# Embedding lookups, pairwise feature dot products and a three-layer network's scores

A Trainium2 kernel in raw Bass, and a series of changes to it. Each change is traced through the code, then its result is given.

The kernel scores 512 samples in four tiles of 128. Thirteen small tables are looked up on TensorE by one-hot matmuls into the two `sums` banks, and the other thirteen are gathered by indirect DMAs from GpSimd and transposed through `rowsT`; both end in `featT`. TensorE then forms pairwise products in the four `gram` banks, ScalarE and VectorE copy and pack them, and a three-layer network follows, whose first two layers take fp32 operands split into high and low `fp32r` parts. At the start `gram` also carries id rows spread over all partitions, from which ScalarE builds `ids_rel` for the first three tables and VectorE the first `HEAD` one-hots. TensorE, ScalarE and VectorE walk one `SCHEDULE`, and counted semaphores order every buffer and PSUM bank between engines.

## The inputs

The reference program's inputs, by name, type and shape:

~~~text
r_dense: float32 [512, 128]
ids: int32 [512, 26]
tbl_0: float32 [1250, 128]
tbl_1: float32 [12500, 128]
tbl_2: float32 [125000, 128]
tbl_3: float32 [1000, 128]
tbl_4: float32 [1250, 128]
tbl_5: float32 [12500, 128]
tbl_6: float32 [1250, 128]
tbl_7: float32 [12500, 128]
tbl_8: float32 [1000, 128]
tbl_9: float32 [1000, 128]
tbl_10: float32 [12500, 128]
tbl_11: float32 [1000, 128]
tbl_12: float32 [12500, 128]
tbl_13: float32 [1000, 128]
tbl_14: float32 [1250, 128]
tbl_15: float32 [1250, 128]
tbl_16: float32 [1250, 128]
tbl_17: float32 [12500, 128]
tbl_18: float32 [1000, 128]
tbl_19: float32 [1250, 128]
tbl_20: float32 [12500, 128]
tbl_21: float32 [1250, 128]
tbl_22: float32 [1250, 128]
tbl_23: float32 [1250, 128]
tbl_24: float32 [12500, 128]
tbl_25: float32 [1250, 128]
W_top1: float32 [479, 512]
b_top1: float32 [512]
W_top2: float32 [512, 256]
b_top2: float32 [256]
W_top3: float32 [256, 1]
~~~

## The kernel

This version passes the check below.

~~~python
import numpy as np
import concourse.bass as bass
from concourse import mybir
from contextlib import ExitStack
P = 128
B = 512
D = 128
TILES = B // P
ROWS = [1250, 12500, 125000, 1000, 1250, 12500, 1250, 12500, 1000, 1000, 12500, 1000, 12500,
        1000, 1250, 1250, 1250, 12500, 1000, 1250, 12500, 1250, 1250, 1250, 12500, 1250]
TABLES = len(ROWS)
FEATURES = TABLES + 1
HIDDEN1, HIDDEN2 = 512, 256
N1 = HIDDEN1 // P
SELECT_PARTS = 125
SELECTED_COUNT = 13
SELECTED = sorted((f for f in range(TABLES) if ROWS[f] <= 1250), key=lambda f: ROWS[f])[:SELECTED_COUNT]
GATHERED = [f for f in range(TABLES) if f not in SELECTED]
PLACES = [ROWS[f] // SELECT_PARTS for f in SELECTED]
MAX_PLACES = max(PLACES)
CHUNK0 = [sum(PLACES[:k]) for k in range(SELECTED_COUNT + 1)]
ROW0_AT = {n: at for at, n in enumerate(sorted(set(PLACES)))}
GROUP = 4
GROUPS = -(-len(GATHERED) // GROUP)
SLOTS = 32
SLOT_FEATURE = [f + 1 for f in GATHERED] + [f + 1 for f in SELECTED] + [0]
DENSE_SLOT = FEATURES - 1
SELECT_SLOT0 = len(GATHERED)
MOVING = FEATURES - 1
FOUR = P // SLOTS
BATCH = 8
BATCHES = P // (BATCH * FOUR)
TWO = 2
PAIR_COLUMNS = TWO * MOVING
GRAM_BANKS = 4
assert BATCH * PAIR_COLUMNS <= 512
HALF = SLOTS // 2
WIDE = MOVING - HALF + 1
NARROW = HALF - 1
TAIL_COLUMNS = HALF - WIDE
BIAS_AT = WIDE * SLOTS
PACKED = 3 * P
assert BIAS_AT < PACKED and TAIL_COLUMNS * (TAIL_COLUMNS + 1) // 2 <= HALF
def packed_at(j):
    if j >= HALF:
        return SLOTS * (j - HALF)
    if j > TAIL_COLUMNS:
        w = HALF - j
        return SLOTS * w + HALF + w
    return HALF + j * (j - 1) // 2
PAIR_CHUNKS = PACKED // P
DENSE_CHUNK = PAIR_CHUNKS
CHUNKS1 = PAIR_CHUNKS + 1
WARM_UP_PRODUCTS = 3
HEAD = 2
ONEHOTS = 12
IDS_BUFFERS = 3
SPREAD_FIRST = 3
PART_BUFFERS = 3
AHEAD = 2
RAW_BUFFERS = 3
WEIGHT_LOADS = 3
W1_HALVES = 1, 0
WEIGHT_COLS = CHUNKS1 * HIDDEN1 // 2
LOADS = SELECTED_COUNT + WEIGHT_LOADS
ACT_SAMPLES = 2 * P
ROWS_BEHIND = 2
DIRECT = 3
PAIR_TILES = 2
LAST = TILES - 1
PAIRS = TILES // PAIR_TILES
SAMPLES = PAIR_TILES * P
BANKS1 = 2
BLOCKS = N1 // BANKS1
N2 = HIDDEN2 // P
assert BLOCKS * SAMPLES == 512 and N2 == 2
def raw_landed_at(n):
    return sum(32 if m < SELECTED_COUNT else 16 for m in range(n % RAW_BUFFERS, n + 1, RAW_BUFFERS))
def behind_pe(gather):
    return min(12 * gather // 5 - 12, CHUNK0[-1])
def schedule():
    order = [("keep_warm", WARM_UP_PRODUCTS), ("spread_ids", 0)]
    for k in range(SELECTED_COUNT):
        if k == 4:
            order.append(("dense_high", 0))
        order += [("select", k), ("rows", 1 if k >= ROWS_BEHIND else 0)]
    P0, P1, P2, P3 = ([("products", BATCHES * t + n) for n in range(BATCHES)] for t in range(TILES))
    row = ("rows", 1)
    order += [
        P0[0], ("weights_in", 0), ("dense_low", 0), row, P0[1], ("weights_in", 1), P0[2], row,
        P0[3], ("pack", 0), P1[0], P1[1], row,
        ("pack_act", 0), ("weights_in", 2), P1[2],
        P1[3], ("pack", 1), ("pairsT", 0),
        P2[0], ("pack_act", 1), P2[1], ("dense", 0), row, ("pairsT", 1),
        P2[2], ("layer1", 0), row,
        P2[3], ("pack", 2),
        P3[0], ("pack_act", 2), P3[1], ("dense", 1), ("pairsT", 2),
        P3[2], P3[3], ("pack", 3), ("pack_act", 3), ("layer2", 0),
        ("pairsT", 3), ("scores", 0), ("layer1", 1), ("layer2", 1), ("scores", 1),
    ]
    group = 0
    for step, n in order:
        if step == "rows":
            for group in range(group, group + n):
                yield step, group
            group += n > 0
        else:
            yield step, n
SCHEDULE = list(schedule())
assert [n for step, n in SCHEDULE if step == "rows"] == list(range(GROUPS * TILES))
def build(nc, idx, ids_by_table, dense_t, tables, w1, w2, b2, w3, out):
    fp32, fp32r, i32 = mybir.dt.float32, mybir.dt.float32r, mybir.dt.int32
    ALU, ACT = mybir.AluOpType, mybir.ActivationFunctionType
    with ExitStack() as ctx:
        def sb(name, shape, dt=fp32):
            return ctx.enter_context(nc.sbuf_tensor(name, shape, dt))
        def sem(name):
            return ctx.enter_context(nc.semaphore(name))
        idx_sb = sb("idx_sb", [P, TILES, TABLES], i32)
        ids_rel = sb("ids_rel", [P, IDS_BUFFERS, B])
        minus_row0 = sb("minus_row0", [P, len(ROW0_AT)])
        partition = sb("partition", [P, 1])
        identity = sb("identity", [P, P])
        raw = sb("raw", [P, RAW_BUFFERS, MAX_PLACES * D])
        table_h = sb("table_h", [P, PART_BUFFERS, MAX_PLACES, D], fp32r)
        table_l = sb("table_l", [P, PART_BUFFERS, MAX_PLACES, D], fp32r)
        onehot = sb("onehot", [P, ONEHOTS, B], fp32r)
        rows = sb("rows", [P, 2, len(GATHERED), D])
        featT = sb("featT", [P, TILES, P // FOUR, FOUR, SLOTS])
        denseT = sb("denseT", [P, B])
        dense_h = sb("dense_h", [P, B], fp32r)
        dense_l = sb("dense_l", [P, B], fp32r)
        products = sb("products", [P, 2, MOVING, SLOTS])
        ids_16 = sb("ids_16", [SELECTED_COUNT, B], mybir.dt.int16)
        ids_16_stored = nc.dram_tensor("ids_16_stored", (SELECTED_COUNT, B), mybir.dt.int16).ap()
        ids_all = sb("ids_all", [P, IDS_BUFFERS, B], mybir.dt.int16)
        ids_rows = sb("ids_rows", [SELECTED_COUNT, B], i32)
        ids_rows_r = sb("ids_rows_r", [P, B], fp32r)
        ones_at = sb("ones_at", [P, SELECTED_COUNT], fp32r)
        narrow = sb("narrow", [P, NARROW, SLOTS])
        packed = sb("packed", [P, 2, PACKED])
        pairs_h = sb("pairs_h", [P, PAIR_CHUNKS, SAMPLES], fp32r)
        pairs_l = sb("pairs_l", [P, PAIR_CHUNKS, SAMPLES], fp32r)
        w1_h = sb("w1_h", [P, CHUNKS1, HIDDEN1], fp32r)
        w1_l = sb("w1_l", [P, CHUNKS1, HIDDEN1], fp32r)
        w2_h, w2_l = (onehot[:, at:at + N1 // 2, :].rearrange("p c (u n) -> p (c u) n", n=HIDDEN2)
                      for at in (0, N1 // 2))
        h1T_h, h1T_l = (onehot[:, at:at + N1 // 2, :].rearrange("p c (u n) -> p (c u) n", n=SAMPLES)
                        for at in (N1, N1 + N1 // 2))
        b2_w3 = sb("b2_w3", [P, 2, N2])
        h2T = sb("h2T", [P, N2, SAMPLES])
        y_row = sb("y_row", [1, SAMPLES])
        y_col = sb("y_col", [P, PAIR_TILES])
        sums = ctx.enter_context(nc.psum_tensor("sums", [P, 2, 512], fp32))
        rowsT = ctx.enter_context(nc.psum_tensor("rowsT", [P, GROUP, P], fp32))
        mlpT = ctx.enter_context(nc.psum_tensor("mlpT", [P, 512], fp32))
        gram = ctx.enter_context(nc.psum_tensor("gram", [P, GRAM_BANKS, 512], fp32))
        idx_landed = sem("idx_landed")
        ids_rows_landed = sem("ids_rows_landed")
        ids_rows_zeroed = sem("ids_rows_zeroed")
        ids_rows_ready = sem("ids_rows_ready")
        ones_ready = sem("ones_ready")
        ids_16_ready = sem("ids_16_ready")
        ids_16_out = sem("ids_16_out")
        ids_landed = [sem(f"ids_landed{k}") for k in range(IDS_BUFFERS)]
        ids_spread = sem("ids_spread")
        first_places_landed = sem("first_places_landed")
        raw_landed = [sem(f"raw_landed{k}") for k in range(RAW_BUFFERS)]
        dense_landed = sem("dense_landed")
        b2_w3_landed = sem("b2_w3_landed")
        rows_landed = [sem(f"rows_landed{s}") for s in range(len(GATHERED))]
        identity_zeroed = sem("identity_zeroed")
        identity_ready = sem("identity_ready")
        partition_ready = sem("partition_ready")
        row0_ready = sem("row0_ready")
        ids_rel_done = sem("ids_rel_done")
        padding_set = sem("padding_set")
        packed_set = sem("packed_set")
        load_high = sem("load_high")
        load_low = sem("load_low")
        dense_copied = sem("dense_copied")
        dense_high = sem("dense_high")
        dense_low = sem("dense_low")
        onehot_built = sem("onehot_built")
        chunk_selected = sem("chunk_selected")
        last_copied_by_dve = sem("last_copied_by_dve")
        selected_copied = sem("selected_copied")
        rows_turned = sem("rows_turned")
        rows_copied = sem("rows_copied")
        products_done = sem("products_done")
        low_quadrants_copied = sem("low_quadrants_copied")
        high_quadrants_copied = sem("high_quadrants_copied")
        wide_turned = sem("wide_turned")
        narrow_turned = sem("narrow_turned")
        packed_by_dve = sem("packed_by_dve")
        packed_by_act = sem("packed_by_act")
        pairs_turned = sem("pairs_turned")
        pairs_high = sem("pairs_high")
        pairs_low = sem("pairs_low")
        h1_summed = sem("h1_summed")
        h1_high = sem("h1_high")
        h1_low = sem("h1_low")
        h2_summed = sem("h2_summed")
        h2_by_act = sem("h2_by_act")
        h2_by_dve = sem("h2_by_dve")
        y_summed = sem("y_summed")
        y_done = sem("y_done")
        stored = [sem(f"stored{t}") for t in range(PAIRS)]
        def slot_view(slot, samples=slice(0, B)):
            return featT[:, samples.start // P:samples.stop // P, :, :, slot].rearrange("p t g b -> p t b g")
        def by_sample(x):
            return x.rearrange("p (t b g) -> p t b g", b=FOUR, g=P // FOUR)
        def group_slots(m):
            return range(GROUP * (m % GROUPS), min(GROUP * (m % GROUPS) + GROUP, len(GATHERED)))
        def high_low(n):
            if n < SELECTED_COUNT:
                first = DIRECT if n == 0 else 0
                return [x[0:SELECT_PARTS, n % PART_BUFFERS, first:PLACES[n], :].rearrange("p r d -> p (r d)")
                        for x in (table_h, table_l)] + [SELECT_PARTS, first * D, PLACES[n] * D]
            n -= SELECTED_COUNT
            if n < 2:
                half = slice(W1_HALVES[n] * CHUNKS1 // 2, (W1_HALVES[n] + 1) * CHUNKS1 // 2)
                return [x[:, half, :].rearrange("p c n -> p (c n)") for x in (w1_h, w1_l)] + [P, 0, WEIGHT_COLS]
            return [x.rearrange("p c n -> p (c n)") for x in (w2_h, w2_l)] + [P, 0, N1 * HIDDEN2]
        def pairsT(t):
            bank = mlpT[:, 0:PACKED] if t < LAST else gram[:, 0, 0:PACKED]
            return bank.rearrange("p (c b) -> p c b", b=P)
        def pairs_of(x, t):
            return x[:, :, P * (t % PAIR_TILES):P * (t % PAIR_TILES + 1)]
        def hidden1(g):
            return [x[:, BLOCKS * g:BLOCKS * (g + 1), :].rearrange("p c b -> p (c b)") for x in (h1T_h, h1T_l)]
        def hidden2(o):
            return (rowsT[:, 0:SAMPLES // P, :].rearrange("p f b -> p (f b)"), mlpT[:, 0:SAMPLES])[o]
        score = rowsT[0:1, 0:SAMPLES // P, :].rearrange("p f b -> p (f b)")
        score_col = rowsT[:, 0, 0:PAIR_TILES]
        def table_parts(n, first=0, end=MAX_PLACES):
            cols = slice(first * D, min(end, PLACES[n]) * D)
            src = tables[SELECTED[n]].rearrange("(p r) d -> p (r d)", r=PLACES[n])
            return [(raw[lo:hi, n % RAW_BUFFERS, cols], src[lo:hi, cols]) for lo, hi in ((0, 112), (112, SELECT_PARTS))]
        block = ctx.enter_context(nc.Block())
        @block.sync
        def _(sp):
            sp.dma_start(ids_rows[:], ids_by_table).then_inc(ids_rows_landed, 16)
            for n in range(LOADS):
                buf = n % RAW_BUFFERS
                if n == AHEAD:
                    sp.wait_ge(ids_16_ready, 1)
                    sp.dma_start(ids_16_stored, ids_16[:]).then_inc(ids_16_out, 16)
                if SPREAD_FIRST <= n < SELECTED_COUNT:
                    if n == SPREAD_FIRST:
                        sp.wait_ge(ids_16_out, 16)
                    if n >= SPREAD_FIRST + IDS_BUFFERS:
                        sp.wait_ge(ids_rel_done, n - IDS_BUFFERS + 1)
                    sp.dma_start(ids_all[:, n % IDS_BUFFERS, :], ids_16_stored[n:n + 1, :].broadcast_to([P, B])
                                 ).then_inc(ids_landed[n % IDS_BUFFERS], 16)
                if n == 0:
                    for dst, src in table_parts(0, end=DIRECT):
                        sp.dma_start(dst, src).then_inc(first_places_landed, 16)
                    for dst, src in table_parts(0, first=DIRECT):
                        sp.dma_start(dst, src).then_inc(raw_landed[0], 16)
                    continue
                if n >= RAW_BUFFERS:
                    sp.wait_ge(load_low, n - RAW_BUFFERS + 1)
                if n == RAW_BUFFERS:
                    sp.wait_ge(chunk_selected, DIRECT)
                if n < SELECTED_COUNT:
                    for dst, src in table_parts(n):
                        sp.dma_start(dst, src).then_inc(raw_landed[buf], 16)
                elif n < SELECTED_COUNT + 2:
                    half = W1_HALVES[n - SELECTED_COUNT]
                    sp.dma_start(raw[:, buf, 0:WEIGHT_COLS], w1[:, WEIGHT_COLS * half:WEIGHT_COLS * (half + 1)]
                                 ).then_inc(raw_landed[buf], 16)
                else:
                    sp.dma_start(raw[:, buf, 0:N1 * HIDDEN2], w2).then_inc(raw_landed[buf], 16)
                if n == 3:
                    sp.dma_start(denseT[:], dense_t).then_inc(dense_landed, 16)
            for at, x in enumerate((b2, w3)):
                sp.dma_start(b2_w3[:, at, :], x.rearrange("o (c p) -> p (o c)", p=P), allow_slow_non_contiguous=True
                             ).then_inc(b2_w3_landed, 16)
            sp.wait_ge(y_done, 1)
            sp.dma_start(out[0:SAMPLES, :].rearrange("(t p) o -> p (t o)", p=P), y_col[:],
                         allow_slow_non_contiguous=True).then_inc(stored[0], 16)
            sp.wait_ge(y_done, 2)
            sp.dma_start(out[SAMPLES:B, :].rearrange("b o -> o b"), y_row[:]).then_inc(stored[1], 16)
            for n in range(PAIRS):
                sp.wait_ge(stored[n], 16)
        @block.gpsimd
        def _(pool):
            nc.gpsimd.iota(partition[:], pattern=[[1, 1]], base=0, channel_multiplier=1,
                           allow_small_or_imprecise_dtypes=True).then_inc(partition_ready, 1)
            nc.gpsimd.memset(identity[:], 0.0).then_inc(identity_zeroed, 1)
            pool.wait_ge(identity_zeroed, 1)
            nc.gpsimd.affine_select(out=identity[:], in_=identity[:], compare_op=ALU.not_equal, fill=1.0, base=0,
                                    pattern=[[-1, P]], channel_multiplier=1).then_inc(identity_ready, 1)
            pool.wait_ge(idx_landed, 16)
            for t in range(TILES):
                for s, f in enumerate(GATHERED):
                    if t >= 1:
                        pool.wait_ge(rows_landed[s], 16 * t)
                    if t >= 2:
                        pool.wait_ge(rows_turned, GROUPS * (t - 2) + s // GROUP + 1)
                    chunks = behind_pe(len(GATHERED) * t + s)
                    if chunks > 0:
                        pool.wait_ge(chunk_selected, chunks)
                    pool.indirect_dma_start(
                        rows[:, t % 2, s, :], None, tables[f],
                        bass.IndirectOffsetOnAxis(ap=idx_sb[:, t, f:f + 1], axis=0)).then_inc(rows_landed[s], 16)
        def copy_batch(copy, n, quadrants):
            t, batch = divmod(n, BATCHES)
            for b in quadrants:
                rows_of_b = slice(SLOTS * b, SLOTS * (b + 1))
                blocks = gram[rows_of_b, n % GRAM_BANKS, 0:BATCH * PAIR_COLUMNS].rearrange(
                    "p (g k) -> p g k", k=PAIR_COLUMNS)
                src = blocks[:, :, MOVING * (b % TWO):MOVING * (b % TWO + 1)].rearrange("p g j -> p j g")
                last = copy(products[rows_of_b, t % 2, :, BATCH * batch:BATCH * (batch + 1)], src)
            return last
        def pack_narrow(copy, t, columns):
            for j in columns:
                last = copy(packed[:, t % 2, packed_at(j):packed_at(j) + j], narrow[:, j - 1, 0:j])
            return last
        @block.scalar
        def _(act):
            def load_in(n):
                high, _, parts, first, cols = high_low(n)
                act.wait_ge(raw_landed[n % RAW_BUFFERS], raw_landed_at(n))
                if PART_BUFFERS <= n < SELECTED_COUNT:
                    act.wait_ge(chunk_selected, CHUNK0[n - PART_BUFFERS + 1])
                elif n == LOADS - 1:
                    act.wait_ge(chunk_selected, CHUNK0[-1])
                nc.scalar.copy(high, raw[0:parts, n % RAW_BUFFERS, first:cols]).then_inc(load_high, 1)
            def ids_in(k):
                buf, at = k % IDS_BUFFERS, ROW0_AT[PLACES[k]]
                if k < SPREAD_FIRST:
                    act.wait_ge(ids_spread, k + 2)
                    ids = gram[0:SELECT_PARTS, k, :]
                else:
                    act.wait_ge(ids_landed[buf], 16 * len(range(SPREAD_FIRST + (k - SPREAD_FIRST) % IDS_BUFFERS, k + 1,
                                                                IDS_BUFFERS)))
                    ids = ids_all[0:SELECT_PARTS, buf, :]
                if k >= IDS_BUFFERS:
                    act.wait_ge(onehot_built, CHUNK0[k - IDS_BUFFERS + 1])
                nc.scalar.activation(ids_rel[0:SELECT_PARTS, buf, :], ids, ACT.Identity,
                                     bias=minus_row0[0:SELECT_PARTS, at:at + 1]).then_inc(ids_rel_done, 1)
            act.dma_start(idx_sb[:], idx.rearrange("p (t f) -> p t f", t=TILES)).then_inc(idx_landed, 16)
            act.wait_ge(partition_ready, 1)
            for places, at in ROW0_AT.items():
                nc.scalar.activation(minus_row0[:, at:at + 1], partition[:], ACT.Identity,
                                     scale=-float(places)).then_inc(row0_ready, 1)
            act.wait_ge(row0_ready, len(ROW0_AT))
            for k in range(AHEAD):
                ids_in(k)
                load_in(k)
            for step, n in SCHEDULE:
                if step == "select":
                    if n + AHEAD < SELECTED_COUNT:
                        ids_in(n + AHEAD)
                        load_in(n + AHEAD)
                    act.wait_ge(chunk_selected, CHUNK0[n + 1])
                    samples = slice(0, B if n < SELECTED_COUNT - 1 else ACT_SAMPLES)
                    nc.scalar.copy(slot_view(SELECT_SLOT0 + n, samples), by_sample(sums[:, n % 2, samples])
                                   ).then_inc(selected_copied, 1)
                elif step == "dense_high":
                    act.wait_ge(dense_landed, 16)
                    nc.scalar.copy(dense_h[:], denseT[:]).then_inc(dense_high, 1)
                    nc.scalar.copy(slot_view(DENSE_SLOT), by_sample(denseT[:])).then_inc(dense_copied, 1)
                elif step == "weights_in":
                    load_in(SELECTED_COUNT + n)
                elif step == "rows":
                    slots = group_slots(n)
                    act.wait_ge(rows_turned, n + 1)
                    dst = featT[:, n // GROUPS, :, :, slots[0]:slots[-1] + 1]
                    nc.scalar.copy(dst.rearrange("p g b f -> p f b g"),
                                   rowsT[:, 0:len(slots), :].rearrange("p f (b g) -> p f b g", b=FOUR)
                                   ).then_inc(rows_copied, 1)
                elif step == "products":
                    act.wait_ge(products_done, n + 1)
                    if n // BATCHES >= 2:
                        act.wait_ge(narrow_turned, n // BATCHES - 1)
                    copy_batch(nc.scalar.copy, n, (0, 1)).then_inc(low_quadrants_copied, 1)
                elif step == "pack_act":
                    act.wait_ge(narrow_turned, n + 1)
                    act.wait_ge(wide_turned, n + 1)
                    pack_narrow(nc.scalar.copy, n, range(2, HALF, 2)).then_inc(packed_by_act, 1)
                elif step == "pairsT":
                    if n >= PAIR_TILES:
                        act.wait_ge(h1_summed, BANKS1 * (n // PAIR_TILES))
                    act.wait_ge(pairs_turned, n + 1)
                    nc.scalar.copy(pairs_of(pairs_h, n), pairsT(n)).then_inc(pairs_high, 1)
                elif step == "layer1":
                    for g in range(BANKS1):
                        act.wait_ge(h1_summed, BANKS1 * n + g + 1)
                        if n >= 1:
                            act.wait_ge(h2_summed, N2 * n)
                        nc.scalar.activation(hidden1(g)[0], sums[:, g, :], ACT.Relu).then_inc(h1_high, 1)
                elif step == "layer2":
                    if n == 0:
                        act.wait_ge(b2_w3_landed, 32)
                    else:
                        act.wait_ge(y_summed, n)
                    act.wait_ge(h2_summed, N2 * n + 1)
                    nc.scalar.activation(h2T[:, 0, :], hidden2(0), ACT.Relu, bias=b2_w3[:, 0, 0:1]).then_inc(h2_by_act, 1)
                elif step == "scores":
                    act.wait_ge(y_summed, n + 1)
                    nc.scalar.copy(*((y_col[:], score_col) if n == 0 else (y_row[:], score))).then_inc(y_done, 1)
        @block.vector
        def _(dve):
            def load_in(n):
                high, low, parts, first, cols = high_low(n)
                if PART_BUFFERS <= n < SELECTED_COUNT:
                    dve.wait_ge(chunk_selected, CHUNK0[n - PART_BUFFERS + 1])
                elif n == LOADS - 1:
                    dve.wait_ge(chunk_selected, CHUNK0[-1])
                dve.wait_ge(load_high, n + 1)
                nc.vector.tensor_tensor(low, raw[0:parts, n % RAW_BUFFERS, first:cols], high.bitcast(fp32),
                                        ALU.subtract).then_inc(load_low, 1)
            def build_onehots(k, places):
                for c in places:
                    n = CHUNK0[k] + c
                    if n >= ONEHOTS:
                        dve.wait_ge(chunk_selected, n - ONEHOTS + 1)
                    nc.vector.tensor_scalar(onehot[0:SELECT_PARTS, n % ONEHOTS, :],
                                            ids_rel[0:SELECT_PARTS, k % IDS_BUFFERS, :], float(c), None,
                                            ALU.is_equal).then_inc(onehot_built, 1)
            nc.vector.memset(packed[:, :, BIAS_AT:], 0.0).then_inc(packed_set, 1)
            dve.wait_ge(packed_set, 1)
            nc.vector.memset(packed[:, :, BIAS_AT:BIAS_AT + 1], 1.0).then_inc(packed_set, 1)
            nc.vector.memset(ids_rows_r[:].bitcast(fp32), 0.0).then_inc(ids_rows_zeroed, 1)
            dve.wait_ge(identity_ready, 1)
            nc.vector.tensor_copy(ones_at[:], identity[:, 0:SELECTED_COUNT]).then_inc(ones_ready, 1)
            dve.wait_ge(ids_rows_zeroed, 1)
            dve.wait_ge(ids_rows_landed, 16)
            nc.vector.tensor_copy(ids_rows_r[0:SELECTED_COUNT, :], ids_rows[:]).then_inc(ids_rows_ready, 1)
            nc.vector.tensor_copy(ids_16[:], ids_rows[:]).then_inc(ids_16_ready, 1)
            for step, n in SCHEDULE:
                if step == "select":
                    if n == 0:
                        dve.wait_ge(ids_spread, 1)
                        dve.wait_ge(row0_ready, len(ROW0_AT))
                        at = ROW0_AT[PLACES[0]]
                        for c in range(HEAD):
                            nc.vector.tensor_scalar(onehot[0:SELECT_PARTS, c, :], gram[0:SELECT_PARTS, SPREAD_FIRST, :],
                                                    minus_row0[0:SELECT_PARTS, at:at + 1], float(c), ALU.add,
                                                    ALU.is_equal).then_inc(onehot_built, 1)
                    dve.wait_ge(ids_rel_done, n + 1)
                    middle = PLACES[n] // 2
                    build_onehots(n, range(HEAD if n == 0 else 0, middle))
                    if n == 0:
                        load_in(0)
                        build_onehots(n, range(middle, PLACES[n]))
                    if n + 1 < SELECTED_COUNT:
                        load_in(n + 1)
                    if n >= 1:
                        build_onehots(n, range(middle, PLACES[n]))
                    if n == SELECTED_COUNT - 1:
                        nc.vector.memset(featT[:].rearrange("p t g b s -> p (t g b) s")[:, :, FEATURES:SLOTS], 0.0
                                         ).then_inc(padding_set, 1)
                        dve.wait_ge(selected_copied, SELECTED_COUNT)
                        samples = slice(ACT_SAMPLES, B)
                        nc.vector.tensor_copy(slot_view(SELECT_SLOT0 + n, samples), by_sample(sums[:, n % 2, samples])
                                              ).then_inc(last_copied_by_dve, 1)
                elif step == "dense_low":
                    dve.wait_ge(dense_high, 1)
                    nc.vector.tensor_tensor(dense_l[:], denseT[:], dense_h[:].bitcast(fp32),
                                            ALU.subtract).then_inc(dense_low, 1)
                elif step == "weights_in":
                    load_in(SELECTED_COUNT + n)
                elif step == "products":
                    dve.wait_ge(products_done, n + 1)
                    if n // BATCHES >= 2:
                        dve.wait_ge(narrow_turned, n // BATCHES - 1)
                    copy_batch(nc.vector.tensor_copy, n, (2, 3)).then_inc(high_quadrants_copied, 1)
                elif step == "pack":
                    dve.wait_ge(low_quadrants_copied, BATCHES * (n + 1))
                    dve.wait_ge(high_quadrants_copied, BATCHES * (n + 1))
                    if n >= 2:
                        dve.wait_ge(pairs_turned, n - 1)
                    nc.vector.transpose(packed[:, n % 2, 0:BIAS_AT],
                                        products[:, n % 2, HALF - 1:, :].rearrange("p j g -> p (j g)")
                                        ).then_inc(wide_turned, 1)
                    if n >= 1:
                        dve.wait_ge(packed_by_act, n)
                        dve.wait_ge(packed_by_dve, n)
                    nc.vector.transpose(narrow[:].rearrange("p j i -> p (j i)"),
                                        products[:, n % 2, 0:HALF - 1, :].rearrange("p j g -> p (j g)")
                                        ).then_inc(narrow_turned, 1)
                    dve.wait_ge(wide_turned, n + 1)
                    dve.wait_ge(narrow_turned, n + 1)
                    pack_narrow(nc.vector.tensor_copy, n, range(1, HALF, 2)).then_inc(packed_by_dve, 1)
                elif step == "pairsT":
                    dve.wait_ge(pairs_high, n + 1)
                    nc.vector.tensor_tensor(pairs_of(pairs_l, n), pairsT(n), pairs_of(pairs_h, n).bitcast(fp32),
                                            ALU.subtract).then_inc(pairs_low, 1)
                elif step == "layer1":
                    for g in range(BANKS1):
                        high, low = hidden1(g)
                        dve.wait_ge(h1_high, BANKS1 * n + g + 1)
                        nc.vector.scalar_tensor_tensor(low, sums[:, g, :], 0.0, high.bitcast(fp32),
                                                       ALU.max, ALU.subtract).then_inc(h1_low, 1)
                elif step == "layer2":
                    if n == 0:
                        dve.wait_ge(b2_w3_landed, 32)
                    else:
                        dve.wait_ge(y_summed, n)
                    dve.wait_ge(h2_summed, N2 * n + 2)
                    nc.vector.tensor_scalar(h2T[:, 1, :], hidden2(1), b2_w3[:, 0, 1:2], 0.0, ALU.add, ALU.max
                                            ).then_inc(h2_by_dve, 1)
        @block.tensor
        def _(pe):
            def layer1_block(u):
                return sums[:, u // BLOCKS, SAMPLES * (u % BLOCKS):SAMPLES * (u % BLOCKS + 1)]
            def spread(table, bank):
                nc.tensor.matmul(gram[:, bank, :], ones_at[:, table:table + 1].broadcast_to([P, P]),
                                 ids_rows_r[:], start=True, stop=True).then_inc(ids_spread, 1)
            groups_turned = layers2_done = pairs_begun = 0
            for step, n in SCHEDULE:
                if step == "keep_warm":
                    pe.wait_ge(identity_ready, 1)
                    for _ in range(n):
                        nc.tensor.matmul(rowsT[:, 0, :], identity[:], identity[:], start=True, stop=True)
                elif step == "spread_ids":
                    pe.wait_ge(ones_ready, 1)
                    pe.wait_ge(ids_rows_ready, 1)
                    for bank in (SPREAD_FIRST, 0):
                        spread(0, bank)
                elif step == "select":
                    if n >= 1:
                        pe.wait_ge(load_low, n + 1)
                    if n >= 2:
                        pe.wait_ge(selected_copied, n - 1)
                    for c in range(PLACES[n]):
                        m = CHUNK0[n] + c
                        dst, hot = sums[:, n % 2, :], onehot[0:SELECT_PARTS, m % ONEHOTS, :]
                        if m == 0:
                            pe.wait_ge(first_places_landed, 32)
                        if m == DIRECT:
                            pe.wait_ge(load_low, 1)
                        if 1 <= m < SPREAD_FIRST:
                            spread(m, m)
                        pe.wait_ge(onehot_built, m + 1)
                        if m < DIRECT:
                            nc.tensor.matmul(dst, raw[0:SELECT_PARTS, 0, D * c:D * (c + 1)], hot.bitcast(fp32),
                                             start=(c == 0), stop=False).then_inc(chunk_selected, 1)
                        else:
                            nc.tensor.matmul(dst, table_h[0:SELECT_PARTS, n % PART_BUFFERS, c, :], hot,
                                             start=(c == 0), stop=False)
                            nc.tensor.matmul(dst, table_l[0:SELECT_PARTS, n % PART_BUFFERS, c, :], hot,
                                             start=False, stop=(c == PLACES[n] - 1)).then_inc(chunk_selected, 1)
                elif step == "rows":
                    t = n // GROUPS
                    if n == 0:
                        pe.wait_ge(identity_ready, 1)
                    else:
                        pe.wait_ge(rows_copied, n)
                    for i, s in enumerate(group_slots(n)):
                        pe.wait_ge(rows_landed[s], 16 * (t + 1))
                        last = nc.tensor.transpose(rowsT[:, i, :], rows[:, t % 2, s, :], identity[:])
                    last.then_inc(rows_turned, 1)
                    groups_turned = n + 1
                elif step == "products":
                    t, batch = divmod(n, BATCHES)
                    if n == 0:
                        pe.wait_ge(selected_copied, SELECTED_COUNT)
                        pe.wait_ge(dense_copied, 1)
                        pe.wait_ge(padding_set, 1)
                        pe.wait_ge(ids_rel_done, SELECTED_COUNT)
                    if n == BATCHES * ACT_SAMPLES // P:
                        pe.wait_ge(last_copied_by_dve, 1)
                    if batch == 0:
                        pe.wait_ge(rows_copied, GROUPS * (t + 1))
                    if n >= GRAM_BANKS:
                        pe.wait_ge(low_quadrants_copied, n - GRAM_BANKS + 1)
                        pe.wait_ge(high_quadrants_copied, n - GRAM_BANKS + 1)
                    for m in range(BATCH):
                        for half in range(FOUR // TWO):
                            two = featT[:, t, BATCH * batch + m, TWO * half:TWO * (half + 1)]
                            dst = gram[TWO * SLOTS * half:TWO * SLOTS * (half + 1), n % GRAM_BANKS,
                                       PAIR_COLUMNS * m:PAIR_COLUMNS * (m + 1)]
                            last = nc.tensor.matmul(
                                dst.rearrange("p (b j) -> p b j", b=TWO),
                                two.rearrange("p b s -> p (b s)"), two[:, :, 1:FEATURES], start=True, stop=True)
                    last.then_inc(products_done, 1)
                elif step == "dense":
                    if n == 0:
                        pe.wait_ge(dense_low, 1)
                        pe.wait_ge(selected_copied, SELECTED_COUNT)
                        pe.wait_ge(last_copied_by_dve, 1)
                        pe.wait_ge(load_low, SELECTED_COUNT + 1)
                    else:
                        pe.wait_ge(h1_low, BANKS1 * n)
                    d_h, d_l = (x[:, SAMPLES * n:SAMPLES * (n + 1)] for x in (dense_h, dense_l))
                    for u in range(N1):
                        w_h, w_l = (x[:, DENSE_CHUNK, P * u:P * (u + 1)] for x in (w1_h, w1_l))
                        for part, (left, right) in enumerate(((w_h, d_h), (w_l, d_h), (w_h, d_l))):
                            nc.tensor.matmul(layer1_block(u), left, right, start=(part == 0 and u % BLOCKS == 0),
                                             stop=False)
                elif step == "pairsT":
                    pe.wait_ge(packed_by_dve, n + 1)
                    pe.wait_ge(packed_by_act, n + 1)
                    if n == 0:
                        pe.wait_ge(packed_set, 2)
                    else:
                        pe.wait_ge(pairs_low, n)
                    if layers2_done >= 1 and n < LAST:
                        pe.wait_ge(h2_by_dve, layers2_done)
                    for c in range(PAIR_CHUNKS):
                        last = nc.tensor.transpose(pairsT(n)[:, c, :], packed[:, n % 2, P * c:P * (c + 1)], identity[:])
                    last.then_inc(pairs_turned, 1)
                    pairs_begun = n + 1
                elif step == "layer1":
                    if n == 0:
                        pe.wait_ge(load_low, SELECTED_COUNT + 2)
                    pe.wait_ge(pairs_high, PAIR_TILES * (n + 1))
                    for g in range(BANKS1):
                        blocks = range(BLOCKS * g, BLOCKS * (g + 1))
                        for u in blocks:
                            for c in range(PAIR_CHUNKS):
                                for w in (w1_h, w1_l):
                                    nc.tensor.matmul(layer1_block(u), w[:, c, P * u:P * (u + 1)], pairs_h[:, c, :],
                                                     start=False, stop=False)
                        pe.wait_ge(pairs_low, PAIR_TILES * (n + 1))
                        for u in blocks:
                            for c in range(PAIR_CHUNKS):
                                last = nc.tensor.matmul(layer1_block(u), w1_h[:, c, P * u:P * (u + 1)], pairs_l[:, c, :],
                                                        start=False,
                                                        stop=(u == blocks[-1] and c == PAIR_CHUNKS - 1))
                        last.then_inc(h1_summed, 1)
                elif step == "layer2":
                    if n == 0:
                        pe.wait_ge(load_low, LOADS)
                        pe.wait_ge(rows_copied, GROUPS * TILES)
                    else:
                        pe.wait_ge(y_done, n)
                    pe.wait_ge(pairs_low, pairs_begun)
                    for g in range(BANKS1):
                        units = range(BLOCKS * g, BLOCKS * (g + 1))
                        for o in range(N2):
                            pe.wait_ge(h1_high, BANKS1 * n + g + 1)
                            for u in units:
                                for w in (w2_h, w2_l):
                                    nc.tensor.matmul(hidden2(o), w[:, u, P * o:P * (o + 1)], h1T_h[:, u, :],
                                                     start=(u == 0 and w is w2_h), stop=False)
                            if g == BANKS1 - 1:
                                pe.wait_ge(h1_low, BANKS1 * (n + 1))
                                for u in range(N1):
                                    last = nc.tensor.matmul(hidden2(o), w2_h[:, u, P * o:P * (o + 1)], h1T_l[:, u, :],
                                                            start=False, stop=(u == N1 - 1))
                                last.then_inc(h2_summed, 1)
                    layers2_done = n + 1
                elif step == "scores":
                    if n == 0:
                        pe.wait_ge(b2_w3_landed, 32)
                    pe.wait_ge(h2_by_act, n + 1)
                    if n == 0:
                        pe.wait_ge(h2_by_dve, 1)
                        for o in range(N2):
                            for t in range(PAIR_TILES):
                                last = nc.tensor.matmul(score_col[:, t:t + 1], h2T[:, o, P * t:P * (t + 1)],
                                                        b2_w3[:, 1, o:o + 1], start=(o == 0 and t == 0),
                                                        stop=(o == N2 - 1 and t == PAIR_TILES - 1))
                        last.then_inc(y_summed, 1)
                    else:
                        nc.tensor.matmul(score, b2_w3[:, 1, 0:1], h2T[:, 0, :], start=True, stop=False)
                        pe.wait_ge(h2_by_dve, n + 1)
                        nc.tensor.matmul(score, b2_w3[:, 1, 1:2], h2T[:, 1, :], start=False, stop=True
                                         ).then_inc(y_summed, 1)
def pair_row(a, b):
    return a * (FEATURES - 1) - a * (a - 1) // 2 + (b - a - 1)
def arrange_w1(w, b):
    arranged = np.zeros((CHUNKS1 * P, HIDDEN1), w.dtype)
    for j in range(1, FEATURES):
        for i in range(j):
            arranged[packed_at(j) + i] = w[pair_row(*sorted((SLOT_FEATURE[i], SLOT_FEATURE[j])))]
    arranged[BIAS_AT] = b
    arranged[DENSE_CHUNK * P:] = w[FEATURES * (FEATURES - 1) // 2:]
    return arranged.reshape(CHUNKS1, P, HIDDEN1).transpose(1, 0, 2).reshape(P, CHUNKS1 * HIDDEN1)
def kernel(**inputs):
    import concourse.bacc as bacc
    from concourse.bass_utils import run_bass_kernel_spmd
    ids, dense = np.asarray(inputs["ids"]), np.asarray(inputs["r_dense"])
    w2 = np.asarray(inputs["W_top2"])
    host = {
        "idx": ids.reshape(TILES, P, TABLES).transpose(1, 0, 2).reshape(P, TILES * TABLES),
        "ids_by_table": ids.T[SELECTED],
        "dense_t": dense.T,
        **{f"tbl_{f}": np.asarray(inputs[f"tbl_{f}"]) for f in range(TABLES)},
        "w1": arrange_w1(np.asarray(inputs["W_top1"]), np.asarray(inputs["b_top1"])),
        "w2": w2.reshape(N1, P, HIDDEN2).transpose(1, 0, 2).reshape(P, N1 * HIDDEN2),
        "b2": np.asarray(inputs["b_top2"]).reshape(1, HIDDEN2),
        "w3": np.asarray(inputs["W_top3"]).reshape(1, HIDDEN2),
    }
    host = {name: np.ascontiguousarray(a) for name, a in host.items()}
    nc = bacc.Bacc("TRN2", target_bir_lowering=False, num_devices=1)
    aps = {name: nc.dram_tensor(name, a.shape, mybir.dt.from_np(a.dtype), kind="ExternalInput").ap()
           for name, a in host.items()}
    out = nc.dram_tensor("y_out", (B, 1), mybir.dt.float32, kind="ExternalOutput").ap()
    build(nc, aps["idx"], aps["ids_by_table"], aps["dense_t"], [aps[f"tbl_{f}"] for f in range(TABLES)],
          aps["w1"], aps["w2"], aps["b2"], aps["w3"], out)
    return run_bass_kernel_spmd(nc, [host], core_ids=[0]).results[0]["y_out"]
~~~

## The check

Each version is built for the chip and then run in the instruction-level simulator with its race detector on. The run must end, and the outputs must be finite and agree with the reference within bounds. A version can fail by a data race (a PSUM bank conflict among them), a semaphore race, a deadlock, NaN or inf, wrong values, a read of memory that it has not written, or a refusal by the build. The simulator fills memory that was never written with NaN and refuses most reads of bytes that still belong to an earlier tile.

## Change 1, to the kernel above

~~~diff
--- before.py
+++ after.py
@@ -13,7 +13,7 @@
 HIDDEN1, HIDDEN2 = 512, 256
 N1 = HIDDEN1 // P
 SELECT_PARTS = 125
-SELECTED_COUNT = 13
+SELECTED_COUNT = 12
 SELECTED = sorted((f for f in range(TABLES) if ROWS[f] <= 1250), key=lambda f: ROWS[f])[:SELECTED_COUNT]
 GATHERED = [f for f in range(TABLES) if f not in SELECTED]
 PLACES = [ROWS[f] // SELECT_PARTS for f in SELECTED]
@@ -79,7 +79,7 @@
 def behind_pe(gather):
     return min(12 * gather // 5 - 12, CHUNK0[-1])
 def schedule():
-    order = [("keep_warm", WARM_UP_PRODUCTS), ("spread_ids", 0)]
+    order = [("keep_warm", WARM_UP_PRODUCTS)] + [("spread_ids", k) for k in range(SPREAD_FIRST)]
     for k in range(SELECTED_COUNT):
         if k == 4:
             order.append(("dense_high", 0))
@@ -91,8 +91,8 @@
         P0[3], ("pack", 0), P1[0], P1[1], row,
         ("pack_act", 0), ("weights_in", 2), P1[2],
         P1[3], ("pack", 1), ("pairsT", 0),
-        P2[0], ("pack_act", 1), P2[1], ("dense", 0), row, ("pairsT", 1),
-        P2[2], ("layer1", 0), row,
+        P2[0], ("pack_act", 1), row, P2[1], ("dense", 0), ("pairsT", 1),
+        P2[2], row, ("layer1", 0), row,
         P2[3], ("pack", 2),
         P3[0], ("pack_act", 2), P3[1], ("dense", 1), ("pairsT", 2),
         P3[2], P3[3], ("pack", 3), ("pack_act", 3), ("layer2", 0),
@@ -331,7 +331,7 @@
             def ids_in(k):
                 buf, at = k % IDS_BUFFERS, ROW0_AT[PLACES[k]]
                 if k < SPREAD_FIRST:
-                    act.wait_ge(ids_spread, k + 2)
+                    act.wait_ge(ids_spread, k + 1)
                     ids = gram[0:SELECT_PARTS, k, :]
                 else:
                     act.wait_ge(ids_landed[buf], 16 * len(range(SPREAD_FIRST + (k - SPREAD_FIRST) % IDS_BUFFERS, k + 1,
@@ -438,7 +438,7 @@
                         dve.wait_ge(row0_ready, len(ROW0_AT))
                         at = ROW0_AT[PLACES[0]]
                         for c in range(HEAD):
-                            nc.vector.tensor_scalar(onehot[0:SELECT_PARTS, c, :], gram[0:SELECT_PARTS, SPREAD_FIRST, :],
+                            nc.vector.tensor_scalar(onehot[0:SELECT_PARTS, c, :], gram[0:SELECT_PARTS, 0, :],
                                                     minus_row0[0:SELECT_PARTS, at:at + 1], float(c), ALU.add,
                                                     ALU.is_equal).then_inc(onehot_built, 1)
                     dve.wait_ge(ids_rel_done, n + 1)
@@ -454,7 +454,7 @@
                     if n == SELECTED_COUNT - 1:
                         nc.vector.memset(featT[:].rearrange("p t g b s -> p (t g b) s")[:, :, FEATURES:SLOTS], 0.0
                                          ).then_inc(padding_set, 1)
-                        dve.wait_ge(selected_copied, SELECTED_COUNT)
+                        dve.wait_ge(chunk_selected, CHUNK0[-1])
                         samples = slice(ACT_SAMPLES, B)
                         nc.vector.tensor_copy(slot_view(SELECT_SLOT0 + n, samples), by_sample(sums[:, n % 2, samples])
                                               ).then_inc(last_copied_by_dve, 1)
@@ -508,9 +508,6 @@
         def _(pe):
             def layer1_block(u):
                 return sums[:, u // BLOCKS, SAMPLES * (u % BLOCKS):SAMPLES * (u % BLOCKS + 1)]
-            def spread(table, bank):
-                nc.tensor.matmul(gram[:, bank, :], ones_at[:, table:table + 1].broadcast_to([P, P]),
-                                 ids_rows_r[:], start=True, stop=True).then_inc(ids_spread, 1)
             groups_turned = layers2_done = pairs_begun = 0
             for step, n in SCHEDULE:
                 if step == "keep_warm":
@@ -518,10 +515,11 @@
                     for _ in range(n):
                         nc.tensor.matmul(rowsT[:, 0, :], identity[:], identity[:], start=True, stop=True)
                 elif step == "spread_ids":
-                    pe.wait_ge(ones_ready, 1)
-                    pe.wait_ge(ids_rows_ready, 1)
-                    for bank in (SPREAD_FIRST, 0):
-                        spread(0, bank)
+                    if n == 0:
+                        pe.wait_ge(ones_ready, 1)
+                        pe.wait_ge(ids_rows_ready, 1)
+                    nc.tensor.matmul(gram[:, n, :], ones_at[:, n:n + 1].broadcast_to([P, P]),
+                                     ids_rows_r[:], start=True, stop=True).then_inc(ids_spread, 1)
                 elif step == "select":
                     if n >= 1:
                         pe.wait_ge(load_low, n + 1)
@@ -534,8 +532,6 @@
                             pe.wait_ge(first_places_landed, 32)
                         if m == DIRECT:
                             pe.wait_ge(load_low, 1)
-                        if 1 <= m < SPREAD_FIRST:
-                            spread(m, m)
                         pe.wait_ge(onehot_built, m + 1)
                         if m < DIRECT:
                             nc.tensor.matmul(dst, raw[0:SELECT_PARTS, 0, D * c:D * (c + 1)], hot.bitcast(fp32),
~~~

This change selects twelve tables instead of thirteen, spreads each of the first three id rows once, moves row steps, and makes VectorE's last copy wait on `chunk_selected`. Two things are to be checked: whether `ids_in(0)` and the `HEAD` one-hots can both safely read `gram` bank 0 under their `ids_spread` waits, and whether ScalarE and VectorE can both safely read the last table's `sums` bank.

PE issues three spreads, into `gram` banks 0, 1 and 2, and each raises `ids_spread` by one, so count 1 stands for bank 0. ScalarE's `ids_in(0)` waits for `k + 1`, which is 1, and reads bank 0. VectorE waits for `ids_spread` 1 and `row0_ready` 2, then reads `gram[0:SELECT_PARTS, 0, :]` for each of two one-hots.

Both reads follow the write, but no line orders one against the other. `row0_ready` is raised by activations ahead of `ids_in(0)`, and VectorE's wait on `ids_rel_done` stands behind the one-hots. The Trainium skill, page "PSUM — Partial Sum Buffer", says that two engines on one bank and quadrant collide even when both only read. Both read partitions 0 to 124 of bank 0, so they race.

For the last table, n = 11, both engines wait for `chunk_selected` 108 and read `sums` bank 1, ScalarE columns 0 to 255 and VectorE 256 to 511. That is a second collision of the same kind, met later because it stands at the last select step.

Verdict: it fails with a data race.

Result: the version failed with a data race.

~~~text
PsumBankConflict: PSUM bank conflict (core 0): DVE READ(gram) and the earlier Activation READ(gram) both use PSUM bank 4, partitions 0-31, and nothing orders them: the earlier instruction is Activation instruction #4 and engine DVE is only synchronized with Activation instructions through #3. Two engines may not access one 2048-byte PSUM bank within the same 32-partition quadrant at the same time, reads included and whether or not their bytes overlap (here partitions 0-124 on Activation and 0-124 on DVE): the bank is one single-ported RAM per partition and the hardware does not arbitrate. On trn2 the NEFF runs to completion and NRT reports TRAINIUM_NC_ERROR_TYPE_PSUM_COLLISION (NRT_EXEC_COMPLETED_WITH_ERR, code 1004), a colliding read can return corrupted data and a colliding Activation or DVE write is mostly dropped; measured for every pairing of a PE write, an Activation read or write and a DVE read or write in one block, clean across quadrants and across banks. Order the two with a semaphore wait, or put them on different banks. (neuron-cc's scheduler fences such pairs, in a pass concourse does not run; Tile serializes the accesses to each PSUM bank.)
[cut]
~~~

## Change 2, to the kernel above

~~~diff
--- before.py
+++ after.py
@@ -13,7 +13,7 @@
 HIDDEN1, HIDDEN2 = 512, 256
 N1 = HIDDEN1 // P
 SELECT_PARTS = 125
-SELECTED_COUNT = 13
+SELECTED_COUNT = 12
 SELECTED = sorted((f for f in range(TABLES) if ROWS[f] <= 1250), key=lambda f: ROWS[f])[:SELECTED_COUNT]
 GATHERED = [f for f in range(TABLES) if f not in SELECTED]
 PLACES = [ROWS[f] // SELECT_PARTS for f in SELECTED]
@@ -79,7 +79,7 @@
 def behind_pe(gather):
     return min(12 * gather // 5 - 12, CHUNK0[-1])
 def schedule():
-    order = [("keep_warm", WARM_UP_PRODUCTS), ("spread_ids", 0)]
+    order = [("keep_warm", WARM_UP_PRODUCTS)] + [("spread_ids", k) for k in range(SPREAD_FIRST)]
     for k in range(SELECTED_COUNT):
         if k == 4:
             order.append(("dense_high", 0))
@@ -91,8 +91,8 @@
         P0[3], ("pack", 0), P1[0], P1[1], row,
         ("pack_act", 0), ("weights_in", 2), P1[2],
         P1[3], ("pack", 1), ("pairsT", 0),
-        P2[0], ("pack_act", 1), P2[1], ("dense", 0), row, ("pairsT", 1),
-        P2[2], ("layer1", 0), row,
+        P2[0], ("pack_act", 1), row, P2[1], ("dense", 0), ("pairsT", 1),
+        P2[2], row, ("layer1", 0), row,
         P2[3], ("pack", 2),
         P3[0], ("pack_act", 2), P3[1], ("dense", 1), ("pairsT", 2),
         P3[2], P3[3], ("pack", 3), ("pack_act", 3), ("layer2", 0),
@@ -508,9 +508,6 @@
         def _(pe):
             def layer1_block(u):
                 return sums[:, u // BLOCKS, SAMPLES * (u % BLOCKS):SAMPLES * (u % BLOCKS + 1)]
-            def spread(table, bank):
-                nc.tensor.matmul(gram[:, bank, :], ones_at[:, table:table + 1].broadcast_to([P, P]),
-                                 ids_rows_r[:], start=True, stop=True).then_inc(ids_spread, 1)
             groups_turned = layers2_done = pairs_begun = 0
             for step, n in SCHEDULE:
                 if step == "keep_warm":
@@ -518,10 +515,11 @@
                     for _ in range(n):
                         nc.tensor.matmul(rowsT[:, 0, :], identity[:], identity[:], start=True, stop=True)
                 elif step == "spread_ids":
-                    pe.wait_ge(ones_ready, 1)
-                    pe.wait_ge(ids_rows_ready, 1)
-                    for bank in (SPREAD_FIRST, 0):
-                        spread(0, bank)
+                    if n == 0:
+                        pe.wait_ge(ones_ready, 1)
+                        pe.wait_ge(ids_rows_ready, 1)
+                    nc.tensor.matmul(gram[:, n, :], ones_at[:, n:n + 1].broadcast_to([P, P]),
+                                     ids_rows_r[:], start=True, stop=True).then_inc(ids_spread, 1)
                 elif step == "select":
                     if n >= 1:
                         pe.wait_ge(load_low, n + 1)
@@ -534,8 +532,6 @@
                             pe.wait_ge(first_places_landed, 32)
                         if m == DIRECT:
                             pe.wait_ge(load_low, 1)
-                        if 1 <= m < SPREAD_FIRST:
-                            spread(m, m)
                         pe.wait_ge(onehot_built, m + 1)
                         if m < DIRECT:
                             nc.tensor.matmul(dst, raw[0:SELECT_PARTS, 0, D * c:D * (c + 1)], hot.bitcast(fp32),
~~~

This change selects twelve tables instead of thirteen, moves row steps, and spreads the first three id rows up front, one matmul each into `gram` banks 0 to 2. Two things are to be checked: whether `ids_spread` reaches every count that `ids_in` waits for, and whether the `gram` bank that the `HEAD` one-hots read has been written with table 0's ids by then.

`spread_ids` runs for n = 0, 1 and 2 with one matmul each, and the spreads inside `select` are removed, so `ids_spread` ends at 3. ScalarE still waits with `act.wait_ge(ids_spread, k + 2)`, for 2, 3 and 4. The count 4 never comes, so `ids_in(2)`, reached at the first select step, would wait for ever. That is one fault, but a stall shows only when every engine has run as far as it can.

VectorE's `HEAD` one-hots still read `gram[0:SELECT_PARTS, SPREAD_FIRST, :]`, which is bank 3. Their waits are `ids_spread` 1, met by the matmul into bank 0, and `row0_ready` 2, met by activations ahead of every `ids_in`.

The three spreads write banks 0 to 2 only. The first matmul into bank 3 belongs to `products` step 3, behind all twelve select steps on PE. The one-hots therefore read unwritten PSUM, and they get there without `ids_in(2)`, so this fault is met before the stall. On a chip they would compare leftover bytes with row numbers.

Verdict: it reads memory that it has not written, or goes out of bounds.

Result: the version read memory that it had not written, or went out of bounds.

~~~text
RuntimeError: Attempt to read data for psum tensor gram (id: 4) accessed memory that's uninitialized
~~~

## Change 3, to the kernel above

~~~diff
--- before.py
+++ after.py
@@ -13,7 +13,7 @@
 HIDDEN1, HIDDEN2 = 512, 256
 N1 = HIDDEN1 // P
 SELECT_PARTS = 125
-SELECTED_COUNT = 13
+SELECTED_COUNT = 12
 SELECTED = sorted((f for f in range(TABLES) if ROWS[f] <= 1250), key=lambda f: ROWS[f])[:SELECTED_COUNT]
 GATHERED = [f for f in range(TABLES) if f not in SELECTED]
 PLACES = [ROWS[f] // SELECT_PARTS for f in SELECTED]
@@ -79,7 +79,7 @@
 def behind_pe(gather):
     return min(12 * gather // 5 - 12, CHUNK0[-1])
 def schedule():
-    order = [("keep_warm", WARM_UP_PRODUCTS), ("spread_ids", 0)]
+    order = [("keep_warm", WARM_UP_PRODUCTS)] + [("spread_ids", k) for k in range(SPREAD_FIRST)]
     for k in range(SELECTED_COUNT):
         if k == 4:
             order.append(("dense_high", 0))
@@ -91,8 +91,8 @@
         P0[3], ("pack", 0), P1[0], P1[1], row,
         ("pack_act", 0), ("weights_in", 2), P1[2],
         P1[3], ("pack", 1), ("pairsT", 0),
-        P2[0], ("pack_act", 1), P2[1], ("dense", 0), row, ("pairsT", 1),
-        P2[2], ("layer1", 0), row,
+        P2[0], ("pack_act", 1), row, P2[1], ("dense", 0), ("pairsT", 1),
+        P2[2], row, ("layer1", 0), row,
         P2[3], ("pack", 2),
         P3[0], ("pack_act", 2), P3[1], ("dense", 1), ("pairsT", 2),
         P3[2], P3[3], ("pack", 3), ("pack_act", 3), ("layer2", 0),
@@ -508,9 +508,6 @@
         def _(pe):
             def layer1_block(u):
                 return sums[:, u // BLOCKS, SAMPLES * (u % BLOCKS):SAMPLES * (u % BLOCKS + 1)]
-            def spread(table, bank):
-                nc.tensor.matmul(gram[:, bank, :], ones_at[:, table:table + 1].broadcast_to([P, P]),
-                                 ids_rows_r[:], start=True, stop=True).then_inc(ids_spread, 1)
             groups_turned = layers2_done = pairs_begun = 0
             for step, n in SCHEDULE:
                 if step == "keep_warm":
@@ -518,10 +515,12 @@
                     for _ in range(n):
                         nc.tensor.matmul(rowsT[:, 0, :], identity[:], identity[:], start=True, stop=True)
                 elif step == "spread_ids":
-                    pe.wait_ge(ones_ready, 1)
-                    pe.wait_ge(ids_rows_ready, 1)
-                    for bank in (SPREAD_FIRST, 0):
-                        spread(0, bank)
+                    if n == 0:
+                        pe.wait_ge(ones_ready, 1)
+                        pe.wait_ge(ids_rows_ready, 1)
+                    for bank in (SPREAD_FIRST, 0) if n == 0 else (n,):
+                        nc.tensor.matmul(gram[:, bank, :], ones_at[:, n:n + 1].broadcast_to([P, P]),
+                                         ids_rows_r[:], start=True, stop=True).then_inc(ids_spread, 1)
                 elif step == "select":
                     if n >= 1:
                         pe.wait_ge(load_low, n + 1)
@@ -534,8 +533,6 @@
                             pe.wait_ge(first_places_landed, 32)
                         if m == DIRECT:
                             pe.wait_ge(load_low, 1)
-                        if 1 <= m < SPREAD_FIRST:
-                            spread(m, m)
                         pe.wait_ge(onehot_built, m + 1)
                         if m < DIRECT:
                             nc.tensor.matmul(dst, raw[0:SELECT_PARTS, 0, D * c:D * (c + 1)], hot.bitcast(fp32),
~~~

This change selects twelve tables instead of thirteen, moves row steps, and issues all four id spreads before the first select step, table 0's into two `gram` banks. Two things are to be checked: whether each `ids_spread` count waited for implies that the `gram` bank then read is written, and whether the `rows` steps number `GROUPS * TILES` and precede the `products` steps that need them.

PE runs `for bank in (SPREAD_FIRST, 0) if n == 0 else (n,)` for n = 0, 1 and 2, so it writes banks 3, 0, 1 and 2 in that order. Each matmul carries one increment, and the Trainium skill, page "TensorE: Matmul & The Clock Gate", states that matmuls complete in program order. Counts 1 to 4 therefore stand for banks 3, 0, 1 and 2. VectorE waits for 1 and reads bank 3. `ids_in(k)` waits for `k + 2`, that is 2, 3 and 4, and reads banks 0, 1 and 2. VectorE and ScalarE never share a bank here, and PE's later spreads go to other banks.

With twelve tables selected, 14 are gathered, and `GROUPS` is still 4, so 16 `rows` steps are due. The select loop yields ten, for k = 2 to 11, and the later list holds six. Before the first `products` step of tiles 0, 1, 2 and 3 stand 10, 12, 13 and 16 of them, against waits for `rows_copied` of 4, 8, 12 and 16. ScalarE walks the same list, so each of these counts is reached.

Verdict: it passes the check.

Result: the version passed the check.

## Change 4, on top of change 3

~~~diff
--- before.py
+++ after.py
@@ -438,7 +438,7 @@
                         dve.wait_ge(row0_ready, len(ROW0_AT))
                         at = ROW0_AT[PLACES[0]]
                         for c in range(HEAD):
-                            nc.vector.tensor_scalar(onehot[0:SELECT_PARTS, c, :], gram[0:SELECT_PARTS, SPREAD_FIRST, :],
+                            nc.vector.tensor_scalar(onehot[0:SELECT_PARTS, c, :], gram[0:SELECT_PARTS, 0, :],
                                                     minus_row0[0:SELECT_PARTS, at:at + 1], float(c), ALU.add,
                                                     ALU.is_equal).then_inc(onehot_built, 1)
                     dve.wait_ge(ids_rel_done, n + 1)
~~~

This change makes the `HEAD` one-hots on VectorE read table 0's ids from `gram` bank 0 instead of bank `SPREAD_FIRST`. Two things are to be checked: whether `ids_spread` at 1 implies that the matmul into `gram` bank 0 has completed, and whether VectorE's reads of that bank and ScalarE's read of it in `ids_in(0)` can safely go unordered.

In the version it starts from, PE issues table 0's two spreads in the order `(SPREAD_FIRST, 0)`, bank 3 and then bank 0, each with one increment. Count 1 of `ids_spread` stands for bank 3 and count 2 for bank 0. VectorE waits with `dve.wait_ge(ids_spread, 1)` and for `row0_ready` 2, which ScalarE raises. Neither says anything about the second matmul. VectorE may therefore read partitions 0 to 124 of `gram` bank 0 while PE is still writing partitions 0 to 127 of it. That is a race between a PE write and a VectorE read of one PSUM bank.

ScalarE's `ids_in(0)` waits for 2 and reads bank 0 as well. Its increment of `ids_rel_done` is awaited by VectorE only behind both one-hots, so the two engines' reads are unordered. The Trainium skill, page "PSUM — Partial Sum Buffer", counts two reads as a collision too, so this is a second fault. It is met later, because ScalarE's read must itself wait for the matmul with which VectorE's first read already races.

Verdict: it fails with a data race.

Result: the version failed with a data race.

~~~text
PsumBankConflict: PSUM bank conflict (core 0): DVE READ(gram) and the earlier PE WRITE(gram) both use PSUM bank 4, partitions 0-31, and nothing orders them: the earlier instruction is PE instruction #5 and engine DVE is only synchronized with PE instructions through #4. Two engines may not access one 2048-byte PSUM bank within the same 32-partition quadrant at the same time, reads included and whether or not their bytes overlap (here partitions 0-127 on PE and 0-124 on DVE): the bank is one single-ported RAM per partition and the hardware does not arbitrate. On trn2 the NEFF runs to completion and NRT reports TRAINIUM_NC_ERROR_TYPE_PSUM_COLLISION (NRT_EXEC_COMPLETED_WITH_ERR, code 1004), a colliding read can return corrupted data and a colliding Activation or DVE write is mostly dropped; measured for every pairing of a PE write, an Activation read or write and a DVE read or write in one block, clean across quadrants and across banks. Order the two with a semaphore wait, or put them on different banks. (neuron-cc's scheduler fences such pairs, in a pass concourse does not run; Tile serializes the accesses to each PSUM bank.)
[cut]
~~~

## Change 5, on top of change 3

~~~diff
--- before.py
+++ after.py
@@ -13,7 +13,7 @@
 HIDDEN1, HIDDEN2 = 512, 256
 N1 = HIDDEN1 // P
 SELECT_PARTS = 125
-SELECTED_COUNT = 12
+SELECTED_COUNT = 13
 SELECTED = sorted((f for f in range(TABLES) if ROWS[f] <= 1250), key=lambda f: ROWS[f])[:SELECTED_COUNT]
 GATHERED = [f for f in range(TABLES) if f not in SELECTED]
 PLACES = [ROWS[f] // SELECT_PARTS for f in SELECTED]
@@ -91,8 +91,8 @@
         P0[3], ("pack", 0), P1[0], P1[1], row,
         ("pack_act", 0), ("weights_in", 2), P1[2],
         P1[3], ("pack", 1), ("pairsT", 0),
-        P2[0], ("pack_act", 1), row, P2[1], ("dense", 0), ("pairsT", 1),
-        P2[2], row, ("layer1", 0), row,
+        P2[0], ("pack_act", 1), P2[1], ("dense", 0), row, ("pairsT", 1),
+        P2[2], ("layer1", 0), row,
         P2[3], ("pack", 2),
         P3[0], ("pack_act", 2), P3[1], ("dense", 1), ("pairsT", 2),
         P3[2], P3[3], ("pack", 3), ("pack_act", 3), ("layer2", 0),
~~~

This change returns `SELECTED_COUNT` to thirteen and the later `rows` steps to their former places, keeping all id spreads ahead of the first select step. Two things are to be checked: whether the `rows` steps number `GROUPS * TILES` and precede the `products` steps that need them, and whether the `ids_spread` waits in `ids_in` and the `HEAD` one-hots still match the order in which the `gram` banks are written.

`SELECTED_COUNT` 13 leaves 13 gathered tables, and `GROUPS` is 13 over 4 rounded up, which is 4, so the assert asks for 16 `rows` steps. The select loop yields eleven, for k = 2 to 12, and the later list holds five. Ahead of the first `products` step of tiles 0, 1, 2 and 3 stand 11, 13, 14 and 16 steps. PE waits there for `rows_copied` 4, 8, 12 and 16, and ScalarE walks the same list, so each count is reached.

The four spreads still go to banks 3, 0, 1 and 2, one increment each, and TensorE completes matmuls in program order. The `HEAD` one-hots wait for 1 and read bank 3. `ids_in(0)`, `ids_in(1)` and `ids_in(2)` wait for 2, 3 and 4 and read banks 0, 1 and 2, so each bank is written before its one reading engine starts. When `products` reuses the banks, PE has waited for `ids_rel_done` 13 and for every `onehot_built` count, so these reads are over.

Verdict: it passes the check.

Result: the version passed the check.
